# A change to a kernel

A Trainium2 kernel in raw Bass. Each change is traced through the code before it is run; then its result is given, and at the end why.

## The inputs

The reference program's inputs, by name, type and shape:

~~~text
x: float32 [1250, 1024]
src: int32 [40000]
dst: int32 [40000]
L0_gnn_W1: float32 [1024, 1500]
L0_gnn_b1: float32 [1500]
L0_gnn_W2: float32 [1500, 1024]
L0_gnn_b2: float32 [1024]
L0_ffn_W: float32 [1024, 1024]
L0_ffn_Wp: float32 [256, 1024]
L0_ffn_bp: float32 [256]
L0_ffn_sim: float32 [256, 4]
L0_ffn_temp: float32 [1]
L0_ffn_Wd0: float32 [1, 1024]
L0_ffn_Wu0: float32 [1024, 1]
L0_ffn_Wd1: float32 [2, 1024]
L0_ffn_Wu1: float32 [1024, 2]
L0_ffn_Wd2: float32 [4, 1024]
L0_ffn_Wu2: float32 [1024, 4]
L0_ffn_Wd3: float32 [8, 1024]
L0_ffn_Wu3: float32 [1024, 8]
~~~

## The kernel

This version passes the check below. Parts that the changes do not touch are left out, as marked.

~~~python
from contextlib import ExitStack
from math import ceil, floor, sqrt
import numpy as np
import concourse.bass as bass
from concourse import mybir
ALU = mybir.AluOpType
ACT = mybir.ActivationFunctionType
F32 = mybir.dt.float32
F16 = mybir.dt.float16
I32 = mybir.dt.int32
AX_X = mybir.AxisListType.X
P = 128
N = 1250
D = 1024
MID = 1500
E = 40000
PROJ = 256
RANKS = (1, 2, 4, 8)
NEXP = len(RANKS)
R = sum(RANKS)
PD = PROJ + R
CLAMP_MAX = float(np.log(1.0 / 0.01))
NT = -(-N // P)
FT = D // P
MT = -(-MID // P)
W = 16
NWIN = NT * P // W
SUP = 2 * W
NSUP = NT * P // SUP
SPT = P // SUP
KEYS = NT * W
NCH = -(-E // P)
CG = -(-NCH // P)
CROWS = CG * P
DSPLIT = [(0, 417), (417, 417), (834, 416)]
MIDP = MT * P
HALF = MIDP // 2
GP = 96
X_SCALE = 1024.0
ONE_PAIR = float(np.ones(2, np.float16).view(np.float32)[0])
T1_SCALE = 8.0
KG = 7
KROW, WIDE = 8, 4
LOAD_AFTER = {5: 1, 2: 0}
KRING = 4 * KG
SRING = 7 * KG
SLOTS = MT + 1
RT = NT // 2
KT = MT // 2
RH, NH = RT * P, D // 2
NG = -(-NCH // KG)
SPAN = 13
SKEYS = SPAN * NT
OVER = (SPAN - 1) * NT
OWN = SUP * NT
WBANK, WBANKS = 4, 4
WSLOTS = [1] * NWIN
WFIRST = list(range(NWIN + 1))
NSLOT = NWIN
def rows(t, n):
    return min(P, n - t * P)
REACH, REACH_0 = 4.8 / sqrt(E), 0.1 * P / E
BELOW, ABOVE, ROUND = 1.5, 0.5, 0.25
def chunk_ends():
    low, high = [], []
    for c in range(NCH):
        u = min((c + 1) * P / E, 1.0)
        a = REACH * sqrt(max(u - u * u, 1e-6)) + REACH_0
        low.append(max(0, ceil(N * max(u - a, 0.0) ** 2 - BELOW - ROUND)))
        high.append(min(N - 1, floor(N * (u + a) ** 2 + ABOVE + ROUND)))
    return low, high
LOW, HIGH = chunk_ends()
assert all((1 + sum(LOW[c] <= d <= HIGH[c] for c in range(NCH))) * P + 1 <= 2048 for d in range(N))
FIRST_CHUNK = [max(c for c in range(NCH) if LOW[c] < SUP * (u + 1)) for u in range(NSUP)]
LAST_CHUNK = [min(c for c in range(NCH) if HIGH[c] >= SUP * u) for u in range(NSUP)]
MARKS = sorted({c for c in range(NCH) if c % KG == 0 or c in LAST_CHUNK}, reverse=True)
def marks_to(c):
    return sum(1 for e in MARKS if e >= c)
def step_of(c):
    return NG - 1 - c // KG
def ended(u):
    return step_of(LAST_CHUNK[u])
NFEAT = 3
FROWS = NFEAT * KG
ONES = 2
DIRECT = 3
AHEAD = 2
def by_step(pairs):
    out = {NG: []}
    for step, item in pairs:
        out.setdefault(min(step, NG), []).append(item)
    return out
def by_vector(u):
    return u % 3 == 0 if u >= NSUP // 2 else u % 2 == 0
def taken_before(u, vector):
    return sum(1 for v in range(u, NSUP) if by_vector(v) == vector)
TAKE_V_AT = by_step((ended(u) + KRING // KG, u) for u in range(NSUP - 1, -1, -1) if by_vector(u))
TAKE_A_AT = by_step((ended(u) + 1, u) for u in range(NSUP - 1, -1, -1) if not by_vector(u))
JOIN_AT = by_step((ended(u) + 2, u) for u in range(NSUP - 2, -1, -1))
TAIL = 1
STATS_AT = by_step((3 + 2 * i, NT - 1 - i) for i in range(NT))
POOL_LO = 4
BATCHES = ((6, 10), (3, 6), (1, 3))
DEG_AT = by_step((ended(SPT * g) + 5, g) for g in range(NT - 1, 0, -1))
FACTOR_AT = {ended(SPT * b[0]) + 5: b for b in BATCHES}
VAL_AT = by_step((ended(SPT * b0) + 6 + b1 - 1 - g, g) for b0, b1 in BATCHES for g in range(b1 - 1, b0 - 1, -1))
HI_AT = by_step((ended(SPT * b0) + 8 + b1 - 1 - g, g) for b0, b1 in BATCHES for g in range(b1 - 1, b0 - 1, -1))
LO_AT = by_step((ended(SPT * b0) + 9 + 2 * (b1 - 1 - g), g) for b0, b1 in BATCHES
                for g in range(b1 - 1, max(b0, POOL_LO) - 1, -1))
SQ_A = 4
SIM_LATER = 5
SQ1_AT = {0: range(SQ_A, SQ_A + 4), 1: range(SQ_A + 4, SQ_A + 8), 2: range(SQ_A + 8, 2 * FT)}
W1_AT = {f: range(*v) for f, v in {3: (0, 3), 4: (3, 8), 5: (8, 12), 6: (12, 16)}.items()}
SQ2_AT = {-1: range(0, 2), 0: range(2, 6), 1: range(6, 9), 2: range(9, 12)}
SQZ_AT = {n: range(i, i + 1) for i, n in enumerate((3, 5, 7, 9, 10, 11, 12, 13, 14, 15, 16, 17, 18, 19, 20, 22))}
W_SUM_AT = 23
MIX_0 = 4
MIX_BUFFERS = {1: (5, 6), 3: (6, 7), 5: (8, 9)}
BUFFER_SLOTS = (1, 2, 5, 9)
S_AT = {10: 0}
SZ_AT = {0: 1, 2: 2, 4: 3, 6: 4, 8: 5}
NZ = 7 * RT
BANKS = ((0, 1, 2, 3, 4), (0, 1, 2, 3, 4), (5, 6, 0, 1, 2), (3, 4, 5, 6, 0), (1, 4, 5, 6, 4), (2, 3, 0, 1, 6),
         (2, 3, 0, 1, 6))
SECOND = ("B11", "B21", "T4", "T2", "T3", "T1", "B22")
STAGED = ("T1", "T3", "T4", "B22", "T2")
S_ORDER = [(s, i) for i in range(KT) for s in (1, 3, 2)] + [(4, i) for i in range(KT)]
Z_SUMS_AT = {6: 4, 8: 5}
S4_AT = {15 + 2 * i: i for i in range(KT)}
def s_at(s, i):
    return S_ORDER.index((s, i)) + 1
def conversion(g, r):
    return {1: 0, 4: RT, 5: 2 * RT, 6: 3 * RT}[g] + r
def bank_read(g, r):
    b = BANKS[g][r]
    for g2, r2 in [(i // RT, i % RT) for i in range(RT * g + r - 1, -1, -1)]:
        if BANKS[g2][r2] == b:
            if g2 in (0, 2):
                return "z_kept", RT * g2 // 2 + r2 + 1
            if g2 == 1:
                return "z_val", r2 + 1
            if g2 < 5:
                return "z_part", RT * (g2 - 3) + r2 + 1
            return "z_sum", RT * (g2 - 4) + r2 + 1
    return "h_val", 3 * MT - (3 if b < 3 else 0)
def build(nc, x, src_rows, dst_rows, ranges, line, member, W1, b1, W2, b2, WT, WpdT, bp, simT, temp, WuT, out):
    with ExitStack() as ctx:
        def sb(name, shape, dt):
            return ctx.enter_context(nc.sbuf_tensor(name, shape, dt))
        def sem(name):
            return ctx.enter_context(nc.semaphore(name))
        adj = sb("adj", [P, NT, NT * P], F16)
        arena2 = sb("arena2", [P, 2 * NT * D + NT * NT * P], F16)
        arena3 = sb("arena3", [P, SLOTS * 2048], F16)
        arena4 = sb("arena4", [P, 2 * NT * D], F16)
        class Carve:
            def __init__(self, arena, size):
                self.arena, self.at, self.size = arena, 0, size
            def take(self, n, dt=F16):
                words = n * (2 if dt != F16 else 1)
                v = self.arena[:, self.at:self.at + words]
                self.at += words
                assert self.at <= self.size, (self.at, self.size)
                return v if dt == F16 else v.bitcast(dt)
        A2, A3, A4 = 2 * NT * D + NT * NT * P, SLOTS * 2048, 2 * NT * D
        adj_flat = adj[:, :, :].rearrange("p t d -> p (t d)")
        pr = adj_flat[:, 0:2 * NT * PROJ].bitcast(F32).rearrange("p (t n) -> p t n", t=NT)
        extra = [adj_flat[:, 2 * NT * PROJ + 2 * D * i:2 * NT * PROJ + 2 * D * (i + 1)].bitcast(F32) for i in range(3)]
        c = Carve(arena2, A2)
        xs_hi = c.take(NT * D).rearrange("p (t f) -> p t f", t=NT)
        xs_lo = c.take(NT * D).rearrange("p (t f) -> p t f", t=NT)
        adj_rest = c.take(NT * NT * P).rearrange("p (t d) -> p t d", t=NT)
        c = Carve(arena2, A2)
        c.take(2 * NT * D)
        feat_words = c.take(NG * P)
        feat_rows = feat_words.rearrange("p (g e) -> p g e", g=NG)
        lines = c.take(KG * P)
        c = Carve(arena2, A2)
        hT = [c.take(MT * NT * P).rearrange("p (m d) -> p m d", m=MT) for _ in range(2)]
        s23_spare = c.take(4 * RH)
        t_early = [hT[h][:, MT - 2:MT, :].rearrange("p m d -> p (m d)") for h in range(2)]
        c = Carve(arena2, A2)
        x2 = c.take(NT * D, F32).rearrange("p (t f) -> p t f", t=NT)
        yT_hi = c.take(FT * NT * P).rearrange("p (k d) -> p k d", k=FT)
        wpd_hi = c.take(FT * PD).rearrange("p (k n) -> p k n", k=FT)
        c = Carve(arena3, A3)
        x_raw = c.take(NT * D, F32).rearrange("p (t f) -> p t f", t=NT)
        slots = arena3[:, :].rearrange("p (s n) -> p s n", s=SLOTS)
        w1_slot = [slots[:, m + 1, :].rearrange("p (h k n) -> p h k n", h=2, k=FT) for m in range(MT)]
        t_buf = [arena3[:, b * 2 * KT * NH:(b + 1) * 2 * KT * NH].rearrange("p (k h n) -> p k h n", k=KT, h=2)
                 for b in range(2)]
        at = 4 * KT * NH
        t_late = [arena3[:, at + 5 * NH * h:at + 5 * NH * (h + 1)] for h in range(2)]
        s23 = [arena3[:, at + 4 * RH * k:at + 4 * RH * (k + 1)] for k in range(KT - 2)]
        s23 = [s23[3], arena3[:, (SLOTS - 2) * 2048:(SLOTS - 2) * 2048 + 4 * RH], *s23[0:3], s23_spare]
        s23 = [v.rearrange("p (s h d) -> p s h d", s=2, h=2) for v in s23]
        c = Carve(arena3, A3)
        yT_lo = c.take(FT * NT * P).rearrange("p (k d) -> p k d", k=FT)
        wpd_lo = c.take(FT * PD + 8)[:, 0:FT * PD].rearrange("p (k n) -> p k n", k=FT)
        at = c.at
        rest2 = c.take(NT * NT * P).rearrange("p (t d) -> p t d", t=NT)
        c.at = at
        w_hi = c.take(FT * D).rearrange("p (k n) -> p k n", k=FT)
        c = Carve(arena4, A4)
        src_hot = c.take(SRING * P).rearrange("p (s n) -> p s n", s=SRING)
        at = c.at
        key_hot = c.take(KRING * SKEYS).rearrange("p (g s n) -> p g s n", s=KG, n=SKEYS)
        carry = c.take(NSUP * OVER).rearrange("p (u n) -> p u n", u=NSUP)
        feat = c.take(3 * CROWS).rearrange("p (j k e) -> p j k e", j=CG, k=3)
        keys = c.take(2 * CROWS).rearrange("p (h j e) -> p h j e", h=2, j=CG)
        slot_key = c.take(NG * KG * 2).rearrange("p (s two) -> p s two", two=2)
        key_iota = c.take(KEYS)
        c.at = -(-c.at // 8) * 8
        place_row = c.take(NG * KROW, I32).rearrange("p (g i) -> p g i", i=KROW)
        key_col = c.take(CROWS, F32)
        src_col = c.take(CROWS, F32)
        c = Carve(arena4, A4)
        c.take(at)
        dst_i, src_i, max_i, diff_i, up_i, low_i, sq_i = (c.take(CROWS, I32).rearrange("p (j e) -> p j e", j=CG)
                                                          for _ in range(7))
        key_slow = arena4[:, at:at + KEYS]
        c = Carve(arena4, A4)
        t1T = [c.take(FT * N).rearrange("p (k d) -> p k d", k=FT) for _ in range(2)]
        c = Carve(arena4, A4)
        z_flat = c.take(2 * NT * D)
        z = z_flat.rearrange("p (j t h n) -> p j t h n", j=2, t=NT, h=2)
        z_acc = z_flat.bitcast(F32).rearrange("p (j t n) -> p j t n", j=2, t=NT)
        c = Carve(arena4, A4)
        w_lo = c.take(FT * D).rearrange("p (k n) -> p k n", k=FT)
        g_rows = c.take(NT * GP).rearrange("p (t r) -> p t r", t=NT)
        gT = c.take(NT * P).rearrange("p (t d) -> p t d", t=NT)
        res = [c.take(D, F32) for _ in range(2)]
        scratch = c.take(NEXP * PROJ, F32).rearrange("p (e n) -> p e n", e=NEXP)
        down = c.take(NT * R, F32).rearrange("p (t r) -> p t r", t=NT)
        gated = c.take(NT * R, F32).rearrange("p (t r) -> p t r", t=NT)
        wu_raw = c.take(D, F32)
        wu = c.take(D)
        stage = sb("stage", [P, 2, D], F32)
        junk = sb("junk", [P, D], mybir.dt.bfloat16)
        val = sb("val", [P, 2, 512], F32)
        row_bc = sb("row_bc", [P, 1280], F32)
        t2_sum = row_bc[:, 0:NH]
        s_temp = [row_bc[:, 0:RH], row_bc[:, RH:2 * RH]]
        sim_bc = row_bc[:, 0:D].rearrange("p (e n) -> p e n", e=NEXP)
        bp_bc = row_bc[:, D:D + PROJ]
        ident = sb("ident", [P, P], F32)
        big16 = sb("big16", [P, 2 * P + 2], F16)
        ident16 = big16[:, P:2 * P]
        next_row, corner = big16[:, P + 1:2 * P + 1], big16[:, 1:P + 1]
        minus16 = sb("minus16", [P, P], F16)
        ones = sb("ones", [P, P], F32)
        ones16 = sb("ones16", [P, 2], F16)
        win_key = sb("win_key", [P, NWIN], F32)
# ... lines 254 to 259 left out
        def col(n):
            used_cols[0] += n
            assert used_cols[0] <= 256
            return cols[:, used_cols[0] - n:used_cols[0]]
# ... lines 264 to 277 left out
        def sm(n):
            used_small[0] += n
            assert used_small[0] <= 320
            return small[:, used_small[0] - n:used_small[0]]
# ... lines 282 to 289 left out
        Z_, G_ = B1_, T1_
        C_H, C_P, C_B, C_L = range(4)
        gate = sb("gate", [P, 13, NT, NEXP], F32)
        zero16 = gate[:].rearrange("p a t e -> p (a t e)").bitcast(F16)
        dots, logit, ex, prob, hit, keep, pick = (gate[:, i] for i in range(7))
        pss, pnorm, gmax, gsum, pscale = (gate[:, 7 + i].rearrange("p t e -> p (t e)")[:, 0:NT] for i in range(5))
        simss, simr, tempv = gate[:, 12, 0], gate[:, 12, 1], gate[:, 12, 2, 0:1]
        psum = ctx.enter_context(nc.psum_tensor("psum", [P, 8 * 512], F32))
        bank = [psum[:, i * 512:(i + 1) * 512] for i in range(8)]
        score = [psum[:, i * 512:(i + 2) * 512] for i in (0, 2)]
        t_dram = nc.dram_tensor("w2_sums_dram", (KT, 2, P, len(STAGED) * NH), F16, kind="Internal").ap()
        feat_dram = nc.dram_tensor("features_dram", (CROWS, NFEAT, P), F16, kind="Internal").ap()
        rest_dram = nc.dram_tensor("adj_rest_dram", (P, NT * NT * P), F16, kind="Internal").ap()
        S = {}
        class Sems:
            def __getitem__(self, name):
                if name not in S:
                    S[name] = sem(name)
                return S[name]
        S_ = Sems()
# ... lines 310 to 314 left out
            def __init__(self, eng, s):
                self.eng, self.s, self.n = eng, S_[s], 0
            def __call__(self, ins):
                self.n += 1
                ins.then_inc(self.s, 1)
                self.eng.wait_ge(self.s, self.n)
# ... lines 321 to 335 left out
        def mixed(k, i):
            return halves[first_mix + 2 * k] + i + 1
# ... lines 338 to 340 left out
        at_buffer, before = [], []
# ... lines 342 to 351 left out
        def loaded(eng, i):
            b, number = at_buffer[i]
            eng.wait_ge(stage_in[b], 16 * number)
            return buffers[b]
        def stage_freed(eng, i):
            if loads[i][0] == "sq":
                eng.wait_ge(S_["stage_sq"], squares[i + 1])
            else:
                eng.wait_ge(S_["stage_lo"], halves[i + 1])
        def places(a, k, c0):
            if a == "W1":
                v = arena3[:, :].rearrange("p (s h k n) -> p s h k n", s=SLOTS, h=2, k=FT)
                q = slice(1 + c0 // P, 1 + (c0 + HALF) // P)
                return v[:, q, 0, k, :], v[:, q, 1, k, :], W1_
            if a == "Wpd":
                return wpd_hi[:, k, :], wpd_lo[:, k, :], PD_
            return w_hi[:, k, :], w_lo[:, k, :], WW_
        def t_out(k):
            return t_late if k >= KT - 2 else t_early
        def mix_places(k, i):
            even, odd = (buffers[at_buffer[first_mix + 2 * k + j][0]] for j in range(2))
            if i < 2:
                return (even, odd)[i][:, 0:NH], t_buf[i][:, k, 0, :], t_buf[i][:, k, 1, :]
            n0, n1 = ((0, D), (D, 2 * D), (4 * NH, 5 * NH))[i - 2]
            o = t_out(k)
            return (even, odd, t2_sum)[i - 2], o[0][:, n0:n1], o[1][:, n0:n1]
        def s_places(s, k):
            if s in (2, 3):
                return s_temp[3 - s], s23[k][:, s - 2, 0, :], s23[k][:, s - 2, 1, :]
            m, c0 = (2 * k, RH) if s == 1 else (2 * k + 1, 0)
            return s_temp[1 if s == 1 else k % 2], hT[0][:, m, c0:c0 + RH], hT[1][:, m, c0:c0 + RH]
        def z_tile(g, r):
            return {1: (0, r), 4: (0, RT + r), 5: (1, RT + r), 6: (1, r)}[g]
        def invert_root(eng, link, square, out, tmp, power=None, root=None):
            if root is None:
                link(eng.tensor_tensor(out, square, power, ALU.pow))
            else:
                link(eng.reciprocal(out, root))
            link(eng.tensor_tensor(tmp, out, out, ALU.mult))
            link(eng.tensor_tensor(tmp, tmp, square, ALU.mult))
            link(eng.tensor_scalar(tmp, tmp, -0.5, 1.5, ALU.mult, ALU.add))
            link(eng.tensor_tensor(out, out, tmp, ALU.mult))
        def scales(eng, link, c):
            link(eng.tensor_tensor(xscale[:, c], isd[:, c], rstd[:, c], ALU.mult))
            link(eng.tensor_scalar(xscale[:, c], xscale[:, c], X_SCALE, None, ALU.mult))
            return eng.tensor_tensor(xbias[:, c], xscale[:, c], nmean[:, c], ALU.mult)
        def wbank(u):
            return bank[WBANK + u % WBANKS]
        def own_part(b):
            return b[:, OVER:OVER + OWN].rearrange("p (d t) -> p t d", t=NT)
        def adj_window(u):
            return adj[:, :, bass.ds(u * SUP, SUP)]
        def rest_window(u):
            return adj_rest[:, :, bass.ds(u * SUP, SUP)]
        def slow_window(b):
            return b[:, 0:OWN].rearrange("p (d t) -> p t d", t=NT)
        NCONST = 8
# ... lines 409 to 413 left out
            def load_x(t):
                m = rows(t, N)
                sp.dma_start(x_raw[0:m, t, :], x[t * P:t * P + m, :]).then_inc(x_in[t], 16)
            def load_features(st):
                g = NG - 1 - st
                c, j = KG * g % P, KG * g // P
                sp.dma_start(feat_rows[0:FROWS, g, :], feat[c:c + KG, j, :, :]).then_inc(feat_in[st], 16)
# ... lines 421 to 462 left out
        def _(gp):
# ... lines 464 to 470 left out
            gp.wait_ge(S_["consts_z"], 3)
            for m, v in ((ident16, 1.0), (ident[:], 1.0), (minus16[:], -1.0)):
                gp.affine_select(out=m, in_=m, compare_op=ALU.not_equal, fill=v, base=0,
                                 pattern=[[-1, P]], channel_multiplier=1).then_inc(S_["consts"], 1)
# ... lines 475 to 488 left out
            def source_lo(g):
                m = rows(g, N)
                gp.wait_ge(S_["xhi_made"], NT - g)
                gp.tensor_tensor(xs_lo[0:m, g, :], x_raw[0:m, g, :], xs_hi[0:m, g, :], ALU.subtract)\
                    .then_inc(S_["xlo_made"], 1)
            def x_val(g):
                m = rows(g, N)
                gp.tensor_scalar(x_raw[0:m, g, :], x_raw[0:m, g, :], xscale[0:m, g:g + 1], xbias[0:m, g:g + 1],
                                 ALU.mult, ALU.add).then_inc(S_["xval_made"], 1)
# ... lines 498 to 507 left out
            def join(u):
                gp.wait_ge(S_["adj_v"], taken_before(u, True))
                gp.wait_ge(S_["adj_a"], taken_before(u, False))
                a = adj[:, :, u * SUP + SUP - SPAN + 1:u * SUP + SUP]
                gp.tensor_tensor(a, a, carry[:, u + 1, :].rearrange("p (d t) -> p t d", t=NT), ALU.add)\
                    .then_inc(S_["joined"], 1)
# ... lines 514 to 598 left out
        def _(dve):
            V = nc.vector
# ... lines 601 to 661 left out
            def x_val(g):
                m = rows(g, N)
                V.tensor_scalar(x_raw[0:m, g, :], x_raw[0:m, g, :], xscale[0:m, g:g + 1], xbias[0:m, g:g + 1],
                                ALU.mult, ALU.add).then_inc(S_["xval_made_v"], 1)
            def source_lo(g):
                m = rows(g, N)
                dve.wait_ge(S_["xhi_made"], NT - g)
                V.tensor_tensor(xs_lo[0:m, g, :], x_raw[0:m, g, :], xs_hi[0:m, g, :], ALU.subtract)\
                    .then_inc(S_["xlo_made_v"], 1)
            def x_stats(t, link):
                m = rows(t, N)
                dve.wait_ge(x_in[t], 16)
                for j in range(2):
                    ins = V.bn_stats(stats[0:m, 6 * j:6 * j + 6], x_raw[0:m, t, j * 512:(j + 1) * 512])
                link(ins)
                link(V.bn_aggr(mv[0:m, :], stats[0:m, :].rearrange("p (a b) -> p a b", a=2)))
                V.tensor_scalar(nmean[0:m, t:t + 1], mv[0:m, 0:1], -1.0, None, ALU.mult)
                V.tensor_scalar(xsq[0:m, 0, t:t + 1], mv[0:m, 1:2], 1e-5, None, ALU.add).then_inc(S_["bn_made"], 1)
# ... lines 680 to 699 left out
                def take(u):
                    dve.wait_ge(S_["mains_done"], marks_to(LAST_CHUNK[u]))
                    ins = V.tensor_copy(adj_window(u), own_part(wbank(u)))
                    if u:
                        ins = V.tensor_copy(carry[:, u, :], wbank(u)[:, 0:OVER])
                    ins.then_inc(S_["adj_v"], 1)
# ... lines 706 to 808 left out
            def mix_lo(k, i):
                value, hi, lo = mix_places(k, i)
                dve.wait_ge(S_["stage_hi"], mixed(k, i))
                V.scalar_tensor_tensor(lo, value, pw[:, W2_:W2_ + 1], hi, ALU.mult, ALU.subtract)\
                    .then_inc(S_["stage_lo"], 1)
# ... lines 814 to 834 left out
            def last_sum(k):
                v = s_temp[k % 2]
                dve.wait_ge(S_["s_lo"], s_at(4, k - 2) if k >= 2 else s_at(2, KT - 1))
                link(V.tensor_tensor(v, hT[0][:, 2 * k + 1, 0:RH], hT[1][:, 2 * k + 1, 0:RH], ALU.add))
                link(V.tensor_tensor(v, v, s23[k][:, 0, 0, :], ALU.subtract))
                V.tensor_tensor(v, v, s23[k][:, 0, 1, :], ALU.subtract).then_inc(S_["s_sum"], 1)
            def s_lo(s, k):
                value, hi, lo = s_places(s, k)
                dve.wait_ge(S_["s_hi"], s_at(s, k))
                V.tensor_tensor(lo, value, hi, ALU.subtract).then_inc(S_["s_lo"], 1)
            def norms_ready(n):
                dve.wait_ge(S_["norm_done"], n)
# ... lines 847 to 856 left out
            def t1_lo(i):
                f, (n0, n) = i // 3, DSPLIT[i % 3]
                dve.wait_ge(S_["t1_hi"], i + 1)
                V.tensor_tensor(t1T[1][:, f, n0:n0 + n], val[:, i % 2, 0:n], t1T[0][:, f, n0:n0 + n], ALU.subtract)\
                    .then_inc(S_["t1_lo"], 1)
# ... lines 862 to 914 left out
            def z_sum(g, r, x, y, op):
                q = conversion(g, r)
                dve.wait_ge(S_["z_lo"], q - 1)
                V.tensor_tensor(val[:, q % 2, :], x, y, op).then_inc(S_["z_sum"], 1)
# ... lines 919 to 991 left out
            def yT_lo_tile(t):
                m = rows(t, N)
                for j in range(2):
                    dve.wait_ge(S_["yt_hi"], 2 * t + j + 1)
                    V.tensor_tensor(yT_lo[:, 4 * j:4 * j + 4, t * P:t * P + m],
                                    bank[6 + j][:, :].rearrange("p (k d) -> p k d", k=4)[:, :, 0:m],
                                    yT_hi[:, 4 * j:4 * j + 4, t * P:t * P + m], ALU.subtract)\
                        .then_inc(S_["yt_lo"], 1)
# ... lines 1000 to 1016 left out
            def sim_products(t):
                m = rows(t, N)
                dve.wait_ge(S_["p_val"], t + 1)
                for e in range(NEXP):
                    if t:
                        dve.wait_ge(S_["dots_made"], NEXP * (t - 1) + e + 1)
                    V.tensor_tensor_reduce(out=scratch[0:m, e, :], in0=pr[0:m, t, :], in1=sim_bc[0:m, e, :],
                                           scale=1.0, scalar=0.0, op0=ALU.mult, op1=ALU.add,
                                           accum_out=dots[0:m, t, e:e + 1]).then_inc(S_["dots_made"], 1)
# ... lines 1026 to 1050 left out
            def each(v):
                return v.unsqueeze(2).to_broadcast([P, NT, NEXP])
# ... lines 1053 to 1113 left out
        def _(act):
            A = nc.scalar.activation
            link = Link(act, "link_a")
            last_note = [None]
            def note_free():
                if last_note[0]:
                    act.wait_ge(S_[last_note[0][0]], last_note[0][1])
            def noted(name, value):
                last_note[0] = (name, value)
# ... lines 1123 to 1132 left out
            def add_up(q, v):
                note_free()
                last_note[0] = None
                return A(junk[:, 0:v.shape[1]], v, ACT.Copy, accum_out=sums[:, q:q + 1])
            def norm(n, q0, q1):
                act.wait_ge(S_["norm_sum"], n)
                A(norms[:, q0:q1], bank[7][:, 0:q1 - q0], ACT.Sqrt).then_inc(S_["norm_done"], 1)
            def split_hi(i):
                kind, a, k, c0, n = loads[i]
                m = rows(k, nrows[a])
                hi, lo, p = places(a, k, c0)
                src = loaded(act, i)[0:m, 0:n]
                if a == "W1":
                    src = src.rearrange("p (s n) -> p s n", n=P)
                A(hi[0:m], src, ACT.Copy, scale=pw[0:m, p:p + 1]).then_inc(S_["stage_hi"], 1)
# ... lines 1148 to 1170 left out
            def degree_out(g, d):
                act.wait_ge(S_["deg_done"], NT - g)
                if g < TAIL:
                    A(last_root[:, g:g + 1], d, ACT.Sqrt)
                A(degv[:, g:g + 1], d, ACT.Copy).then_inc(S_["degree_out"], 1)
            def source_hi(g):
                m = rows(g, N)
                if g >= TAIL:
                    act.wait_ge(S_["xval_made"], NT - g)
                else:
                    act.wait_ge(S_["xval_made_v"], TAIL - g)
                A(xs_hi[0:m, g, :], x_raw[0:m, g, :], ACT.Copy).then_inc(S_["xhi_made"], 1)
            def take(u):
                act.wait_ge(S_["mains_done"], marks_to(LAST_CHUNK[u]))
                A(adj_window(u), own_part(wbank(u)), ACT.Copy)
                A(carry[:, u, :], wbank(u)[:, 0:OVER], ACT.Copy).then_inc(S_["adj_a"], 1)
            def take_rest(u, from_bank, number):
                act.wait_ge(S_["sub_done"], number)
                A(rest_window(u), slow_window(from_bank), ACT.Copy).then_inc(S_["rest_made"], 1)
# ... lines 1190 to 1205 left out
            with act.If(bad == 0):
                def source_hots(st):
# ... lines 1208 to 1212 left out
                    q = KG * st % SRING
                    A(src_hot[:, q:q + n, :].rearrange("p s n -> p (s n)"), score[st % 2][:, 0:n * P], ACT.Relu)\
                        .then_inc(S_["src_made"], 1)
                    for t in DEG_AT.get(st, ()):
                        degree_out(t, score[st % 2][:, KG * P + t:KG * P + t + 1])
                act.wait_ge(S_["turned"], 1)
                act.wait_ge(S_["slot_keys_v"], 1)
# ... lines 1220 to 1272 left out
                    act.wait_ge(S_["t1_val"], i + 1)
                    A(t1T[0][:, f, n0:n0 + n], val[:, i % 2, 0:n], ACT.Copy).then_inc(S_["t1_hi"], 1)
                    act.wait_ge(S_["t1_hi"], i + 1)
                    note_free()
                    A(junk[:, 0:n], t1T[0][:, f, n0:n0 + n], ACT.Square, accum_out=t1_ss[:, i:i + 1])\
                        .then_inc(S_["t1_sq"], 1)
                    noted("t1_sq", i + 1)
                for i in SQ1_AT.get(f, ()):
                    square(i)
                if f == 2:
                    act.wait_ge(S_["stage_sq"], 2 * FT)
                    link(add_up(W1_, w1_ss))
                    act.wait_ge(S_["b1_in"], 16)
                    A(junk[:, 0:MT], b1c, ACT.Square, accum_out=sums[:, B1_:B1_ + 1]).then_inc(S_["norm_in"], 1)
                    noted("norm_in", 1)
                if f == 3:
                    norm(1, W1_, B1_ + 1)
                    act.wait_ge(S_["w1_scaled"], 1)
                for i in W1_AT.get(f, ()):
                    split_hi(n1[i])
            act.wait_ge(S_["t1_sq"], 3 * FT)
            add_up(T1_, t1_ss).then_inc(S_["norm_in"], 1)
            noted("norm_in", 2)
            s2 = [i for i, l in enumerate(loads) if l[0] == "sq" and l[1] == "W2"]
            norm(2, T1_, T1_ + 1)
            for k in SQ2_AT[-1]:
                square(s2[k])
            act.wait_ge(S_["h_coef"], 1)
            for mt in range(MT):
                m = P
                act.wait_ge(S_["h_mm"], mt + 1)
                if mt == 0:
                    act.wait_ge(S_["t1_lo"], 3 * FT)
                    act.wait_ge(S_["spilled"], 16)
                for j in range(3):
                    i, (n0, n) = 3 * mt + j, DSPLIT[j]
                    if i >= 2:
                        act.wait_ge(S_["h_lo"], i - 1)
                    A(val[0:m, i % 2, 0:n], bank[3 * (mt % 2) + j][0:m, 0:n], ACT.Relu, bias=b1s[0:m, mt:mt + 1],
                      scale=coef[0:m, C_H:C_H + 1]).then_inc(S_["h_val"], 1)
                    act.wait_ge(S_["h_val"], i + 1)
                    A(hT[0][0:m, mt, n0:n0 + n], val[0:m, i % 2, 0:n], ACT.Copy).then_inc(S_["h_hi"], 1)
                    act.wait_ge(S_["h_hi"], i + 1)
                    note_free()
                    A(junk[0:m, 0:n], hT[0][0:m, mt, n0:n0 + n], ACT.Square, accum_out=h_ss[0:m, i:i + 1])\
                        .then_inc(S_["h_sq"], 1)
                    noted("h_sq", i + 1)
                for k in SQ2_AT.get(mt, ()):
                    square(s2[k])
                if mt == 2:
                    act.wait_ge(S_["stage_sq"], squares[s2[-1] + 1])
                    add_up(W2_, w2_ss).then_inc(S_["norm_in"], 1)
                    noted("norm_in", 3)
                if mt == MIX_0:
                    norm(3, W2_, W2_ + 1)
                    act.wait_ge(S_["w2_scaled"], 1)
                if mt - MIX_0 - 1 in range(KT):
                    mix_hi(mt - MIX_0 - 1, 2, 5)
                if mt - MIX_0 in range(KT):
                    mix_hi(mt - MIX_0, 0, 2)
                if mt in S_AT:
                    for s in (1, 3, 2):
                        s_hi(s, S_AT[mt])
                if mt == MT - 3:
                    act.wait_ge(S_["t_stored"], 32 * (KT - 2))
            act.wait_ge(S_["h_sq"], 3 * MT)
            add_up(H_, h_ss).then_inc(S_["norm_in"], 1)
            noted("norm_in", 4)
            sw = [i for i, l in enumerate(loads) if l[0] == "sq" and l[1] in ("Wpd", "W")]
            for n in range(NZ):
                g, r = divmod(n, RT)
                if g in (0, 2):
                    act.wait_ge(S_["z_mm"], n + 1)
                    A(z_acc[:, 1, r, :] if g == 0 else z_acc[:, 0, RT + r, :], bank[BANKS[g][r]], ACT.Copy)\
                        .then_inc(S_["z_kept"], 1)
                elif g == 1:
                    act.wait_ge(S_["z_mm"], n + 1)
                    act.wait_ge(S_["z_lo"], r - 1) if r >= 2 else act.wait_ge(S_["h_lo"], 3 * MT)
                    A(val[:, r % 2, :], bank[BANKS[1][r]], ACT.Copy, scale=zcoef[:, r:r + 1]).then_inc(S_["z_val"], 1)
                    act.wait_ge(S_["z_val"], r + 1)
                    A(z[:, 0, r, 0, :], val[:, r % 2, :], ACT.Copy).then_inc(S_["z_hi"], 1)
                elif g >= 4:
                    q, (j, t) = conversion(g, r), z_tile(g, r)
                    m = rows(t, N)
                    act.wait_ge(S_["z_sum"], q - RT + 1)
                    A(z[0:m, j, t, 0, :], val[0:m, q % 2, :], ACT.Copy, scale=zcoef[0:m, t:t + 1])\
                        .then_inc(S_["z_hi"], 1)
                if n == RT - 1:
                    norm(4, H_, H_ + 1)
                    act.wait_ge(S_["z_coef"], 1)
                if n in SZ_AT:
                    for s in (1, 3, 2):
                        s_hi(s, SZ_AT[n])
                if n in S4_AT:
                    s_hi(4, S4_AT[n])
                for k in SQZ_AT.get(n, ()):
                    square(sw[k])
                if n == W_SUM_AT:
                    act.wait_ge(S_["stage_sq"], squares[-1])
                    link(add_up(PD_, wpd_ss))
                    add_up(WW_, w_ss).then_inc(S_["norm_in"], 1)
                    noted("norm_in", 5)
            norm(5, PD_, WW_ + 1)
            act.wait_ge(S_["f_coef"], 1)
            def yT_hi_tile(t):
                m = rows(t, N)
                for j in range(2):
                    act.wait_ge(S_["yt_mm"], 2 * t + j + 1)
                    A(yT_hi[:, 4 * j:4 * j + 4, t * P:t * P + m],
                      bank[6 + j][:, :].rearrange("p (k d) -> p k d", k=4)[:, :, 0:m], ACT.Copy)\
                        .then_inc(S_["yt_hi"], 1)
            npd = [i for i, l in enumerate(loads) if l[0] == "split" and l[1] == "Wpd"]
            for t in range(NT):
                m = rows(t, N)
                act.wait_ge(S_["ln_var"], t + 1)
                A(lnr[0:m, 0:1], mv[0:m, 1:2], ACT.Sqrt, bias=eps_c[0:m, :]).then_inc(S_["ln_std"], 1)
                act.wait_ge(S_["ln_coef"], t + 1)
                if t == 0:
                    act.wait_ge(S_["z_lo"], 2 * NT)
                else:
                    act.wait_ge(S_["yt_mm"], 2 * t)
                A(val[0:m, :, :].rearrange("p a b -> p (a b)"), x2[0:m, t, :], ACT.Identity, bias=lnr[0:m, 3:4],
                  scale=lnr[0:m, 2:3]).then_inc(S_["y_made"], 1)
                if t >= 1:
                    yT_hi_tile(t - 1)
                if t < 4:
                    for k in (2 * t, 2 * t + 1):
                        split_hi(npd[k])
                if t == 4:
                    act.wait_ge(S_["sim_in"], 48)
                    note_free()
                    for e in range(NEXP):
                        link(A(junk[:, 0:PROJ], sim_bc[:, e, :], ACT.Square, accum_out=simss[:, e:e + 1]))
                    last_note[0] = None
                    A(simr, simss, ACT.Sqrt).then_inc(S_["sim_norm"], 1)
            yT_hi_tile(NT - 1)
            nw = [i for i, l in enumerate(loads) if l[0] == "split" and l[1] == "W"]
            act.wait_ge(S_["o_mm"], NT)
            for t in range(NT):
                m = rows(t, N)
                if t < FT // 2:
                    for k in (2 * t, 2 * t + 1):
                        split_hi(nw[k])
                act.wait_ge(S_["p_val"], t + 1)
                note_free()
                A(junk[0:m, 0:PROJ], pr[0:m, t, :], ACT.Square, accum_out=pss[0:m, t:t + 1])\
                    .then_inc(S_["p_sq"], 1)
                noted("p_sq", t + 1)
                if t == FT:
                    act.wait_ge(S_["wu_in"], 48)
                    note_free()
                    A(junk[0:R, 0:D], wu_raw[0:R, :], ACT.Square, accum_out=sums[0:R, WU_:WU_ + 1])\
                        .then_inc(S_["norm_in"], 1)
                    noted("norm_in", 6)
            norm(6, WU_, WU_ + 1)
            act.wait_ge(S_["p_sq"], NT)
            A(pnorm, pss, ACT.Sqrt).then_inc(S_["p_norm"], 1)
            A(tempe, tempv, ACT.Exp).then_inc(S_["temp_exp"], 1)
            act.wait_ge(S_["exp_in"], 1)
            A(ex, logit, ACT.Exp).then_inc(S_["exp_out"], 1)
        @block.tensor
        def _(pe):
            T = nc.tensor
            pe.wait_ge(S_["consts"], NCONST - 2)
            pe.wait_ge(S_["cleared"], 8)
            pe.wait_ge(S_["ends_made"], 1)
            T.matmul(bank[6][:, 0:2 * CG], next_row, ends16[:], start=True, stop=False, skip_group_check=True)
            T.matmul(bank[6][:, 0:2 * CG].rearrange("p (k j) -> p k j", k=2)[:, :, 0:CG - 1], corner,
                     ends16[:].rearrange("p (k j) -> p k j", k=2)[:, :, 1:CG], start=False, stop=True,
                     skip_group_check=True).then_inc(S_["shifted"], 1)
            pe.wait_ge(S_["odd_made"], 1)
            T.matmul(bank[7][0:1, 0:1], badc[:, 0:1], ones[:, 0:1], start=True, stop=True).then_inc(S_["flag_sum"], 1)
            pe.wait_ge(S_["keys_ready"], 1)
            for j in range(CG):
                ins = T.matmul(bank[4][:, j * P:(j + 1) * P], keys[:, 0, j, :], ident16, start=True, stop=True)
            ins.then_inc(S_["turned"], 1)
            pe.wait_ge(S_["places_cut"], 1)
            for j in range(CG):
                ins = T.matmul(bank[5][0:1, j * P:(j + 1) * P], place16[:, j:j + 1], ident16, start=True, stop=True)
            ins.then_inc(S_["places_turned"], 1)
            def close_slow(b, i, t):
                T.matmul(slow_window(b)[:, bass.ds(t, 1), :], ident16, ident16[:, i * SUP:(i + 1) * SUP],
                         start=False, stop=True, skip_group_check=True).then_inc(S_["win_done"], 1)
            def subtract(u, b):
                T.matmul(slow_window(b), minus16[:], adj_window(u), start=False, stop=True,
                         skip_group_check=True).then_inc(S_["sub_done"], 1)
            def degrees(g, parts, d):
                for i, a in enumerate(parts):
                    for t in range(NT):
                        ins = T.matmul(d, a[:, t, g * P:(g + 1) * P], ones16[:, 0:1], start=(i == 0 and t == 0),
                                       stop=(i == len(parts) - 1 and t == NT - 1))
                ins.then_inc(S_["deg_done"], 1)
            def t1_part(f, t, js, first, last):
                m = rows(t, N)
                for p, xp in enumerate((xs_hi, xs_lo)):
                    for j in js:
                        n0, n = DSPLIT[j]
                        ins = T.matmul(bank[3 * (f % 2) + j][:, 0:n], xp[0:m, t, f * P:(f + 1) * P],
                                       adj[0:m, t, n0:n0 + n], start=(first and p == 0), stop=(last and p == 1),
                                       skip_group_check=True)
                return ins
            def sources_ready(t):
                if t >= POOL_LO:
                    pe.wait_ge(S_["xlo_made"], NT - t)
                else:
                    pe.wait_ge(S_["xlo_made_v"], POOL_LO - t)
            def broadcast(q):
                j = 2 - q
                pe.wait_ge(S_["diag_made"], q + 1)
                for i in range(4 * j, min(4 * j + 4, NT)):
                    k = (i % 4) * P
                    ins = T.matmul(bank[7 - q % 2][:, k:k + P], ones[:], val[:, q % 2, k:k + P], start=True, stop=True)
                ins.then_inc(S_["bcast_made"], 1)
            pe.wait_ge(S_["flag_set"], 1)
            bad = pe.value_load(flag_i[0:1, 0:1], min_val=0, max_val=P)
            with pe.If(bad == 0):
                place = [[pe.alloc_register(f"place{h}_{i}") for i in range(KROW)] for h in range(2)]
                def scores(st):
                    g = NG - 1 - st
                    if st >= 2:
                        pe.wait_ge(S_["src_made"], st - 1)
                    for t in DEG_AT.get(st - 2, ()):
                        pe.wait_ge(S_["degree_out"], NT - t)
                    for t in DEG_AT.get(st, ()):
                        pe.wait_ge(S_["joined"], NSUP - 1 - SPT * t)
                        degrees(t, (adj,), score[st % 2][:, KG * P + t:KG * P + t + 1])
                    if st < DIRECT:
                        pe.wait_ge(feat_in[st], 16)
                    elif st == DIRECT:
                        pe.wait_ge(S_["feat_rest"], 16)
                    width = min(KG, NCH - KG * g) * P
                    for c0, c1 in ((0, 512), (512, width)):
                        ins = T.matmul(score[st % 2][:, c0:c1], feat_rows[:, g, :], lines[:, c0:c1], start=True,
                                       stop=True)
                    ins.then_inc(S_["score_made"], 1)
                def open_window(u):
                    if u + WBANKS < NSUP:
                        pe.wait_ge(S_["adj_v"], taken_before(u + WBANKS, True))
                        pe.wait_ge(S_["adj_a"], taken_before(u + WBANKS, False))
                    if u == NSUP - WBANKS:
                        pe.wait_ge(S_["slot_keys_v"], 1)
                        pe.wait_ge(S_["slot_keys_a"], 1)
                    for lo, hi in ((0, OVER), (OWN, OVER + OWN)) if u < NSUP - 2 else ((0, OVER + OWN),):
                        T.matmul(wbank(u)[:, lo:hi], ident16, zero16[:, lo:hi], start=(lo == 0), stop=False,
                                 skip_group_check=True)
                    T.matmul(own_part(wbank(u))[:, u // SPT, :], ident16,
                             ident16[:, u % SPT * SUP:(u % SPT + 1) * SUP], start=False, stop=False,
                             skip_group_check=True)
                def load_places(st, part):
                    pe.load(place[st % 2][part * WIDE:(part + 1) * WIDE],
                            place_row[0:1, NG - 1 - st, part * WIDE:(part + 1) * WIDE])
                pe.wait_ge(S_["line_in"], 16 * (KG + 1))
                for st in range(AHEAD):
                    scores(st)
                pe.wait_ge(S_["places_made"], 1)
                for part in range(KROW // WIDE):
                    load_places(0, part)
                for st in range(NG):
                    g = NG - 1 - st
                    n = min(KG, NCH - KG * g)
                    if st + AHEAD < NG:
                        scores(st + AHEAD)
                    at = [pe.snap(r, min_val=512 * WBANK, max_val=512 * (WBANK + WBANKS - 1) + NT * (SUP - 1))
                          for r in place[st % 2][0:n]]
                    pe.wait_ge(S_["src_made"], st + 1)
                    pe.wait_ge(S_["key_made"], st + 1)
                    for i in range(n - 1, -1, -1):
                        c = KG * g + i
                        for u in range(NSUP - 1, -1, -1):
                            if FIRST_CHUNK[u] == c:
                                open_window(u)
                        ins = T.matmul(psum[:, bass.ds(at[i], SKEYS)], src_hot[:, KG * st % SRING + i, :],
                                       key_hot[:, st % (KRING // KG), i, :], start=False, stop=False,
                                       skip_group_check=True)
                        if c in MARKS:
                            ins.then_inc(S_["mains_done"], 1)
                        if g and i in LOAD_AFTER:
                            load_places(st + 1, LOAD_AFTER[i])
                    if g and n <= max(LOAD_AFTER):
                        load_places(st + 1, LOAD_AFTER[max(LOAD_AFTER)])
                pe.wait_ge(S_["joined"], NSUP - 1 - DSPLIT[1][0] // SUP)
                for t in (9, 8):
                    sources_ready(t)
                    t1_part(0, t, (1, 2), t == 9, False)
                pe.wait_ge(S_["joined"], NSUP - 1)
                degrees(0, (adj,), bank[7][:, 0:1])
                for t in (9, 8):
                    t1_part(0, t, (0,), t == 9, False)
                for t in (7, 6):
                    sources_ready(t)
                    t1_part(0, t, (0, 1, 2), False, False)
            with pe.Else():
                pe.wait_ge(S_["feat_made"], 3)
                pe.wait_ge(S_["slow_keys"], 1)
                pe.wait_ge(S_["places_made"], 1)
                for i, parts in enumerate(((keys[:, 0], keys[:, 1]), (feat[:, :, 2],))):
                    for j in range(CG):
                        for h, v in enumerate(parts):
                            ins = T.matmul(bank[4 + i][:, j * P:(j + 1) * P], v[:, j, :], ident16,
                                           start=(h == 0), stop=(h == len(parts) - 1))
                    ins.then_inc(S_["slow_turned"], 1)
                pe.sem_inc(S_["slow_used"], 1)
                def slow_windows(g):
                    for j in range(SPT):
                        u = SPT * g + j
                        T.matmul(bank[j][:, 0:W], ident16, zero16[:, 0:W], start=True, stop=False,
                                 skip_group_check=True)
                        for h in range(2):
                            with pe.Fori(0, NCH) as c:
                                pe.wait_ge(S_["slow_made"], (2 * u + h) * NCH + c + 1)
                                T.matmul(bank[j][:, h * KEYS:(h + 1) * KEYS], src_hot[:, 0, :], key_slow,
                                         start=False, stop=True, skip_group_check=True).then_inc(S_["slow_used"], 1)
                        close_slow(bank[j], j, g)
                        pe.wait_ge(S_["slow_taken"], u + 1)
                        subtract(u, bank[j])
                slow_windows(0)
                with pe.Fori(1, NT) as g:
                    pe.wait_ge(S_["rest_made"], SPT * g)
                    slow_windows(g)
                pe.wait_ge(S_["rest_made"], NSUP)
                for g in range(NT - 1, -1, -1):
                    if g < NT - 1:
                        pe.wait_ge(S_["degree_out"], NT - 1 - g)
                    degrees(g, (adj, adj_rest), bank[7][:, g:g + 1])
                for t in range(NT - 1, 5, -1):
                    sources_ready(t)
                    t1_part(0, t, (0, 1, 2), t == 9, False)
            def norm_mm(n, q0, q1):
                pe.wait_ge(S_["norm_in"], n)
                if n == 1:
                    pe.wait_ge(S_["bcast_used"], 3)
                else:
                    pe.wait_ge(S_["norm_done"], n - 1)
                T.matmul(bank[7][:, 0:q1 - q0], ones[:], sums[:, q0:q1], start=True, stop=True)\
                    .then_inc(S_["norm_sum"], 1)
            def t1_rest(f):
                with pe.If(big > 0):
                    for t in range(NT):
                        m = rows(t, N)
                        for xp in (xs_hi, xs_lo):
                            for j, (n0, n) in enumerate(DSPLIT):
                                T.matmul(bank[3 * (f % 2) + j][:, 0:n], xp[0:m, t, f * P:(f + 1) * P],
                                         adj_rest[0:m, t, n0:n0 + n], start=False, stop=False, skip_group_check=True)
            for t in (5, 4):
                sources_ready(t)
                t1_part(0, t, (0, 1, 2), False, False)
            pe.wait_ge(S_["degree_out"], NT)
            broadcast(0)
            for t in (3, 2):
                sources_ready(t)
                t1_part(0, t, (0, 1, 2), False, False)
            pe.wait_ge(S_["big_col"], 1)
            T.matmul(bank[6][0:1, 0:1], bigc[:, 0:1], ones[:, 0:1], start=True, stop=True).then_inc(S_["big_sum"], 1)
            sources_ready(1)
            t1_part(0, 1, (0, 1, 2), False, False)
            for t in range(NT - 1, 4, -1):
                t1_part(1, t, (0, 1, 2), t == NT - 1, False)
            pe.wait_ge(S_["big_set"], 1)
            big = pe.value_load(flag_i[0:1, 1:2], min_val=0, max_val=P)
            broadcast(1)
            t1_rest(0)
            sources_ready(0)
            t1_part(0, 0, (0, 1, 2), False, True).then_inc(S_["t1_mm"], 1)
            pe.wait_ge(S_["bcast_used"], 1)
            broadcast(2)
            for t in range(4, 0, -1):
                t1_part(1, t, (0, 1, 2), False, False)
            t1_rest(1)
            t1_part(1, 0, (0, 1, 2), False, True).then_inc(S_["t1_mm"], 1)
            for f in range(2, FT):
                pe.wait_ge(S_["t1_val"], 3 * (f - 1))
                for t in range(NT - 1, -1, -1):
                    if t == 0:
                        t1_rest(f)
                    ins = t1_part(f, t, (0, 1, 2), t == NT - 1, t == 0)
                    if f == 4 and t == 4:
                        norm_mm(1, W1_, B1_ + 1)
                ins.then_inc(S_["t1_mm"], 1)
            for mt in range(MT):
                m = P
                if mt < 2:
                    pe.wait_ge(S_["t1_val"], 3 * (FT - 1 + mt))
                else:
                    pe.wait_ge(S_["h_val"], 3 * (mt - 1))
                for k in range(FT):
                    if mt == 0:
                        pe.wait_ge(S_["t1_lo"], 3 * (k + 1))
                        pe.wait_ge(S_["stage_lo"], 2 * (k + 1))
                    for q, (wp, tp) in enumerate(((0, 0), (0, 1), (1, 0))):
                        for j, (n0, n) in enumerate(DSPLIT):
                            ins = T.matmul(bank[3 * (mt % 2) + j][0:m, 0:n], w1_slot[mt][:, wp, k, 0:m],
                                           t1T[tp][:, k, n0:n0 + n], start=(k == 0 and q == 0),
                                           stop=(k == FT - 1 and q == 2))
                ins.then_inc(S_["h_mm"], 1)
                if mt == 0:
                    norm_mm(2, T1_, T1_ + 1)
                if mt == MIX_0:
                    norm_mm(3, W2_, W2_ + 1)
            def first_factor(g, hp, k, r):
                if g in (3, 4):
                    return s23[k][:, g - 3, hp, r * P:r * P + P]
                m, c0 = {0: (2 * k, 0), 1: (2 * k + 1, 0), 2: (2 * k + 1, RH), 5: (2 * k, RH), 6: (2 * k + 1, 0)}[g]
                return hT[hp][:, m, c0 + r * P:c0 + r * P + P]
            def factors_ready(g, k):
                if g < 2:
                    pe.wait_ge(S_["h_lo"], 3 * (2 * k + g + 1))
                    pe.wait_ge(S_["stage_lo"], mixed(k, g))
                elif g == 2:
                    pe.wait_ge(S_["h_edge"], 4)
                else:
                    pe.wait_ge(S_["s_lo"], s_at({3: 2, 4: 3, 5: 1, 6: 4}[g], k))
                if g > 1:
                    pe.wait_ge(S_["t_loaded"], 32 * (g - 1))
            for n in range(NZ):
                g, r = divmod(n, RT)
                name, value = bank_read(g, r)
                pe.wait_ge(S_[name], value)
                onto = g in (1, 6)
                for k in range(KT):
                    if r == 0:
                        factors_ready(g, k)
                    for q, (hp, wp) in enumerate(((0, 0), (0, 1), (1, 0))):
                        ins = T.matmul(bank[BANKS[g][r]], first_factor(g, hp, k, r), t_buf[g % 2][:, k, wp, :],
                                       start=(k == 0 and q == 0 and not onto), stop=(k == KT - 1 and q == 2),
                                       skip_group_check=True)
                ins.then_inc(S_["z_mm"], 1)
                if n == RT - 1:
                    norm_mm(4, H_, H_ + 1)
# ... lines 1701 to 1715 left out
            def conv2(t, s, a, first, last):
                m, K = rows(t, N), rows(s, N)
                for p in range(2):
                    for j in range(2):
                        ins = T.matmul(bank[2 * ((t + 1) % 3) + j][0:m, :], a[0:K, s, t * P:t * P + m],
                                       z[0:K, j, s, p, :], start=(first and p == 0),
                                       stop=(last and p == 1), skip_group_check=True)
                return ins
# ... lines 1724 to 1795 left out
            for i in range(NT):
                ins = T.transpose(bank[6 + i // 5][:, :].bitcast(F16)[0:GP, (i % 5) * P:(i % 5 + 1) * P],
                                  g_rows[:, i, :], ident16)
            ins.then_inc(S_["gt_mm"], 1)
            pe.wait_ge(S_["gt_made"], 1)
# ... lines 1801 to 1806 left out
def square_line():
    l = np.arange(P)
    out = np.zeros((P, P), np.float16)
    out[0], out[1], out[2], out[3], out[4] = -1, -1, 2 * l, -(l * l // 16 * 16), 1 - l * l % 16
    return out
def slot_members():
    out = np.zeros((NWIN + 1, NSLOT + 1), np.float16)
    out[:NWIN, NSLOT] = -KEYS * np.arange(NWIN)
    for w in range(NWIN):
        out[w, WFIRST[w]:WFIRST[w + 1]] = 1
        out[NWIN, WFIRST[w]:WFIRST[w + 1]] = np.arange(WSLOTS[w])
    return out
def kernel(**inputs):
# ... lines 1820 to 1842 left out
    args = [nc.dram_tensor("in_" + k, v.shape, mybir.dt.from_np(v.dtype), kind="ExternalInput").ap()
            for k, v in arrays.items()]
    o = nc.dram_tensor("out", (N, D), F32, kind="ExternalOutput").ap()
# ... lines 1846 to 1849 left out
~~~

## The check

Each version is built for the chip and then run in the instruction-level simulator with its race detector on. The run must end, and the outputs must be finite and agree with the reference within bounds. A version can fail by a data race, a semaphore race, a deadlock, NaN or inf, wrong values, a read of memory that it has not written, or a refusal by the build. The simulator fills memory that was never written with NaN and refuses most reads of bytes that still belong to an earlier tile.

## Change 1, to the kernel above

~~~diff
--- before.py
+++ after.py
@@ -85,6 +85,8 @@
 ONES = 2
 DIRECT = 3
 AHEAD = 2
+FILL = 8
+EARLY_FILL = (7, 4, 1)
 def by_step(pairs):
     out = {NG: []}
     for step, item in pairs:
@@ -1435,13 +1437,19 @@
             T = nc.tensor
             pe.wait_ge(S_["consts"], NCONST - 2)
             pe.wait_ge(S_["cleared"], 8)
+            def early_fill(n):
+                for _ in range(n):
+                    T.matmul(bank[0], ident16, zero16[:, 0:512], start=True, stop=True)
+            early_fill(EARLY_FILL[0])
             pe.wait_ge(S_["ends_made"], 1)
             T.matmul(bank[6][:, 0:2 * CG], next_row, ends16[:], start=True, stop=False, skip_group_check=True)
             T.matmul(bank[6][:, 0:2 * CG].rearrange("p (k j) -> p k j", k=2)[:, :, 0:CG - 1], corner,
                      ends16[:].rearrange("p (k j) -> p k j", k=2)[:, :, 1:CG], start=False, stop=True,
                      skip_group_check=True).then_inc(S_["shifted"], 1)
+            early_fill(EARLY_FILL[1])
             pe.wait_ge(S_["odd_made"], 1)
             T.matmul(bank[7][0:1, 0:1], badc[:, 0:1], ones[:, 0:1], start=True, stop=True).then_inc(S_["flag_sum"], 1)
+            early_fill(EARLY_FILL[2])
             pe.wait_ge(S_["keys_ready"], 1)
             for j in range(CG):
                 ins = T.matmul(bank[4][:, j * P:(j + 1) * P], keys[:, 0, j, :], ident16, start=True, stop=True)
@@ -1532,6 +1540,8 @@
                     n = min(KG, NCH - KG * g)
                     if st + AHEAD < NG:
                         scores(st + AHEAD)
+                    for _ in range(FILL):
+                        T.matmul(score[st % 2][:, KG * P + NT:], ident16, zero16[:, 0:P - NT], start=True, stop=True)
                     at = [pe.snap(r, min_val=512 * WBANK, max_val=512 * (WBANK + WBANKS - 1) + NT * (SUP - 1))
                           for r in place[st % 2][0:n]]
                     pe.wait_ge(S_["src_made"], st + 1)
~~~

### Trace

1. Hunks in order.
 - Constants: `FILL = 8` and `EARLY_FILL = (7, 4, 1)`.
 - Tensor queue start: `early_fill` writes `bank[0]` from `ident16` and `zero16[:, 0:512]`, with 7, 4 and 1 matmuls at three places.
 - Fast path loop: after `scores(st + AHEAD)`, eight matmuls write `score[st % 2][:, KG * P + NT:]`. No semaphore is added anywhere.

2. Shapes. `zero16` is a view of `gate`, 13*10*4 fp32, so 1040 fp16 columns, and 0:512 fits. `bank[0]` holds 512 fp32, one bank. The loop fill covers 896+10 = 906 to 1024, 118 columns, and `P - NT` is 118. `score[0]` is banks 0 and 1, `score[1]` is banks 2 and 3, so the fill lands in bank 1 or 3, columns 394 to 511. One bank per matmul and fp16 operands from SBUF: legal.

3. Is `zero16` written before the early read? TensorE waits `consts` at `NCONST - 2` = 6 and `cleared` at 8. The clearing instructions and the numbering of `consts` are in left-out lines. `ident16` overlaps `next_row` and `corner`, read after the same waits by the old code. The gate clearing cannot be placed from the printed lines, so no finding rests on it.

4. Does `early_fill` disturb a group or a reader in bank 0? The open group `start=True, stop=False` is in bank 6 and both its matmuls come between fills. The flag product is in bank 7, the turns in banks 4 and 5. The first printed use of bank 0 afterwards is `scores(0)` or `slow_windows`, both on the same engine, where matmuls complete in program order. No printed ScalarE or VectorE access reads bank 0 this early. Nothing is wrong in that hunk.

5. Does the loop fill destroy values? Score columns are 0:896 and degree columns are 896+t, t at most 9, so 905. The fill starts at 906. Its `start=True` clears the written-bits of the bank, but the score and degree groups there are already stopped, and the bits do not change data. Window accumulation is in banks 4 to 7. Values stand.

6. Who else uses banks 1 and 3 during the fill? ScalarE runs `A(src_hot[...], score[st % 2][:, 0:n * P], ACT.Relu)`, then `degree_out` at column `KG * P + t`. NCH = 313 and NG = 45. Trip st = 0: `scores(2)` waits `src_made` 1, writes `score[0]` and increments `score_made` to 3. The fill then writes bank 1. Step 2 reads g = 42, n = 7, columns 0:896, so bank 1 columns 0 to 383. The wait in `source_hots` is left out, but the only signal printed for that data is `score_made`, raised before the fill. No later increment from TensorE covers the fill before that read.

7. Could ScalarE still be held back by other work? At st = 0 it may be doing step 1 in banks 2 and 3. `scores(1)` was signalled long before, so step 1 may be finished too. A slow ScalarE would make overlap less likely in time, but it supplies no semaphore order.

8. Middle trip, st = 20: `scores(22)` waits `src_made` 21 and raises `score_made` to 23. Fill writes bank 1 while ScalarE may begin step 22 in bank 1. Again `pe.wait_ge(S_["src_made"], st + 1)` after the fill asks only for 21, already met.

9. Last trips. At st = 43, `st + AHEAD < NG` is false, so no scores wait runs. The last one was `scores(44)` at st = 42, which needed `src_made` 43. Step 43's read of `score[1]`, bank 3, is signalled by `src_made` 44. The fill writes bank 3 before the wait for 44. At st = 44 the fill writes bank 1 before the wait for 45, while ScalarE may be reading step 44 there. These two are unordered from the other side too, even if ScalarE is a step behind.

10. Do disjoint columns save it? The Trainium skill's PSUM page states that a TensorE write and a ScalarE read in one bank and quadrant collide even at disjoint columns, and that ordering must go by bank and quadrant. The fill writes all 128 partitions, so every quadrant is shared. The old code observes this: `scores` waits `degree_out` for `DEG_AT.get(st - 2)`, although score columns and degree columns never overlap. The slow path waits the same way before the next column of bank 7. The fill has no such wait.

11. Weighing. No wait cycle is added, shapes are legal, values are preserved, and the early fills look clean apart from unseen clearing lines. The loop fill leaves a TensorE write and a ScalarE read of bank 1 or 3 unordered, first at st = 0 and most plainly at st = 43 and 44. A detector that judges by bank should report it. One that compares only bytes would let it pass, which is the remaining doubt. The forecast is a PSUM bank conflict.

Verdict before the run: it fails with a data race (chance of passing: 27 in 100).

### Result

The version failed with a data race.

~~~text
PsumBankConflict: PSUM bank conflict (core 0): Activation READ(psum) and the earlier PE WRITE(psum) both use PSUM bank 1, partitions 0-31, and nothing orders them: the earlier instruction is PE instruction #35 and engine Activation is only synchronized with PE instructions through #27.
Prior Instruction I-3989 :  PE Matmult out=[dt.float32@psum_set+906:[[4096, 128], [1, 118]]] in=[dt.float16@gate_set:[[1040, 128], [1, 118]], dt.float16@big16_set+128:[[258, 128], [1, 128]]] start_tensor_calc=True stop_tensor_calc=True tile_size=(128, 128) tile_position=(0, 0) 
Current Instruction I-2600 : ACT Activation wait:S[score_made]>=3 out=[dt.float16@arena4_set+1792:[[20480, 128], [1, 896]]] in=[dt.float32@psum_set:[[4096, 128], [1, 896]], 0, 1, 0] func=ActivationFunctionType.Relu  update:S[src_made]++1
~~~

## Trying a fix

Step 6 found this: PE #35 is trip 0's eighth fill at column 906, bank 1; `score_made` 3 orders Activation only through #27, the last matmul of `scores(2)`. The fill must follow the bank's old readers and precede its next signal, so it belongs inside `scores`, after its waits.

~~~diff
--- before.py
+++ after.py
@@ -1502,4 +1502,6 @@
                     for t in DEG_AT.get(st - 2, ()):
                         pe.wait_ge(S_["degree_out"], NT - t)
+                    for _ in range(FILL):
+                        T.matmul(score[st % 2][:, KG * P + NT:], ident16, zero16[:, 0:P - NT], start=True, stop=True)
                     for t in DEG_AT.get(st, ()):
                         pe.wait_ge(S_["joined"], NSUP - 1 - SPT * t)
@@ -1541,6 +1543,4 @@
                     if st + AHEAD < NG:
                         scores(st + AHEAD)
-                    for _ in range(FILL):
-                        T.matmul(score[st % 2][:, KG * P + NT:], ident16, zero16[:, 0:P - NT], start=True, stop=True)
                     at = [pe.snap(r, min_val=512 * WBANK, max_val=512 * (WBANK + WBANKS - 1) + NT * (SUP - 1))
                           for r in place[st % 2][0:n]]
~~~

Each fill now follows `src_made` and `degree_out` for the bank's previous use and precedes `score_made` for its next, so both ScalarE reads are ordered. The 45 calls keep all 360 fills, and none remains unguarded in trips 43 and 44. No semaphore count changes. Degree and score groups start after the fill. Left-out early readers of banks 1 and 3 are a small risk, since `scores` already writes those banks. Chance of passing: 90 in 100.

The patched version passed the check.

The run confirms that the check accepts the moved fills and the kept early fills; it was not run on a chip. The patch cures the fault and keeps all 360 loop fills. It gives up filler in trips 43 and 44, and puts eight fills ahead of each `score_made`. "Each fill now follows `src_made` and `degree_out`" is too wide: at st = 0 and 1 no `src_made` wait runs, since no earlier score step used the banks.

## Why change 1 failed

The rule is the Trainium skill's, on its PSUM page: a TensorE write and a ScalarE read are kept apart by bank and quadrant, not by bytes. Before the change, the last writes to a score pair ahead of ScalarE's read were the score matmuls, and `score_made` covered them.

A chip could be harmed (not run): the page says such a pair, when the two accesses overlap in time, raises an error even at disjoint columns, and the reader mostly gets wrong data.

The trace in hindsight. The forecast before the change's run was right. Step 6 decided it, by placing `score_made` 3 before the fill and step 2's read in bank 1. Step 10 supplied the bank rule, and the result settles step 11's doubt whether the detector judges by bank or by byte. Step 3 left the clearing of `zero16` open because those lines are not printed; the patched version keeps the early fills, and the check accepts them. Step 9's late conflicts at st = 43 and 44 agree with the printed waits, but the failing run stopped before reaching them. The patched version has no fill at those places.

To carry over. When filler matmuls are added on TensorE, find for each the bank and quadrants it writes, the wait that orders it after another engine's last read or write there, and the increment, on the filler or on a later matmul or drain, that the next such access waits for. Unused columns are not a safe target while another engine accesses the same bank and quadrant.
